# A change to a kernel

A Trainium2 kernel in Tile. Each change is traced through the code before it is run; then its result is given, and at the end why.

## The inputs

The reference program's inputs, by name, type and shape:

~~~text
x: float32 [1, 384, 384, 128]
L0_conv_norm_g: float32 [128]
L0_conv_norm_b: float32 [128]
L0_conv_Wl: float32 [128, 128]
L0_conv_bl: float32 [128]
L0_conv_Wlg: float32 [128, 128]
L0_conv_blg: float32 [128]
L0_conv_Wr: float32 [128, 128]
L0_conv_br: float32 [128]
L0_conv_Wrg: float32 [128, 128]
L0_conv_brg: float32 [128]
L0_conv_onorm_g: float32 [128]
L0_conv_onorm_b: float32 [128]
L0_conv_Wout: float32 [128, 128]
L0_conv_bout: float32 [128]
L0_conv_Wg: float32 [128, 128]
L0_conv_bg: float32 [128]
L1_conv_W_left: float32 [128, 128]
L1_conv_b_left: float32 [128]
L1_conv_W_right: float32 [128, 128]
L1_conv_b_right: float32 [128]
L1_conv_W_gate: float32 [128, 128]
L1_conv_b_gate: float32 [128]
L1_conv_W_eq: float32 [128, 128]
L1_conv_b_eq: float32 [128]
L1_conv_W_out: float32 [128, 128]
L1_conv_b_out: float32 [128]
L1_conv_ln_scale: float32 [128]
L1_conv_ln_bias: float32 [128]
~~~

## The kernel

This version passes the check below.

~~~python
from contextlib import ExitStack
import concourse.bass as bass
import concourse.tile as tile
from concourse import mybir
from concourse.masks import make_identity
from concourse._compat import with_exitstack
F32 = mybir.dt.float32
AF = mybir.ActivationFunctionType
ALU = mybir.AluOpType
PSUM = bass.MemoryType.PSUM
DRAM = bass.MemoryType.DRAM
P = 128
EPS = 1e-5
@with_exitstack
def triangle_then_gated_row_kernel(ctx: ExitStack, tc: tile.TileContext, a: dict, out: bass.AP):
    nc = tc.nc
    x = a["x"].rearrange("b i j c -> (b i) j c")
    y = out.rearrange("b i j c -> (b i) j c")
    N, _, C = x.shape
    H = a["L0_conv_Wl"].shape[1]
    assert C == P and H == P and N % P == 0
    NB = N // P
    G = 64
    NG = N // G
    XR = 16
    RG = 4
    cpool = ctx.enter_context(tc.tile_pool(name="const", bufs=1))
    dpool = ctx.enter_context(tc.tile_pool(name="scratch", bufs=1, space=DRAM))
    lr_d = dpool.tile([H, N, N, 2], F32, name="lr_d")
    core_d = dpool.tile([N, H, N], F32, name="core_d")
    def const(shape, name):
        return cpool.tile(shape, F32, tag=name, name=name)
    def load(dst, src):
        nc.sync.dma_start(out=dst, in_=src)
    def column(name):
        t = const([P, 1], "col_" + name)
        load(t, a[name].rearrange("(p o) -> p o", o=1))
        return t
    def matrix(name):
        t = const([P, P], "mat_" + name)
        load(t, a[name])
        return t
    ident = const([P, P], "ident")
    make_identity(nc, ident)
    avg = const([P, P], "avg")
    nc.vector.memset(avg, 1.0 / P)
    mhalf = const([P, XR], "mhalf")
    nc.vector.memset(mhalf, -0.5)
    wcat = const([P, 4 * H], "wcat")
    bcat = const([1, 4 * H], "bcat")
    for n, (w, b) in enumerate((("Wl", "bl"), ("Wr", "br"), ("Wlg", "blg"), ("Wrg", "brg"))):
        load(wcat[:, n * H:(n + 1) * H], a["L0_conv_" + w])
        load(bcat[:, n * H:(n + 1) * H], a["L0_conv_" + b].rearrange("(o h) -> o h", o=1))
    g0, b0 = column("L0_conv_norm_g"), column("L0_conv_norm_b")
    go, bo = column("L0_conv_onorm_g"), column("L0_conv_onorm_b")
    wout0, bout0 = matrix("L0_conv_Wout"), column("L0_conv_bout")
    wg0, bg0 = matrix("L0_conv_Wg"), column("L0_conv_bg")
    wleft, bleft = matrix("L1_conv_W_left"), column("L1_conv_b_left")
    weq, beq = matrix("L1_conv_W_eq"), column("L1_conv_b_eq")
    wright, bright = matrix("L1_conv_W_right"), column("L1_conv_b_right")
    wgate, bgate = matrix("L1_conv_W_gate"), column("L1_conv_b_gate")
    wout1, bout1 = matrix("L1_conv_W_out"), column("L1_conv_b_out")
    lns, lnb = const([P, C], "lns"), const([P, C], "lnb")
    load(lns, a["L1_conv_ln_scale"].partition_broadcast(P))
    load(lnb, a["L1_conv_ln_bias"].partition_broadcast(P))
    wz = const([P, 4 * H], "wz")
    wc = const([P, C], "wc")
    bz = const([P, 1], "bz")
    with tc.tile_pool(name="prep", bufs=1) as pp, tc.tile_pool(name="prep_ps", bufs=1, space=PSUM) as ps:
        d = pp.tile([P, 1], F32, name="d")
        nc.vector.tensor_sub(d, b0, g0)
        m1 = pp.tile([P, P], F32, name="m1")
        nc.vector.tensor_scalar(m1, avg, d, None, ALU.mult)
        p1 = ps.tile([P, 4 * H], F32, name="p1")
        nc.tensor.matmul(p1, lhsT=m1, rhs=wcat, start=True, stop=False)
        nc.tensor.matmul(p1, lhsT=avg[0:1, :], rhs=bcat, start=False, stop=True)
        nc.vector.scalar_tensor_tensor(wz, wcat, g0, p1, ALU.mult, ALU.add)
        m2 = pp.tile([P, P], F32, name="m2")
        nc.vector.tensor_scalar(m2, avg, go, -1.0, ALU.mult, ALU.mult)
        p2 = ps.tile([P, C], F32, name="p2")
        nc.tensor.matmul(p2, lhsT=m2, rhs=wout0, start=True, stop=True)
        nc.vector.scalar_tensor_tensor(wc, wout0, go, p2, ALU.mult, ALU.add)
        p3 = ps.tile([P, 1], F32, name="p3")
        nc.tensor.matmul(p3, lhsT=wout0, rhs=bo, start=True, stop=True)
        nc.vector.tensor_add(bz, p3, bout0)
        nc.vector.tensor_add(wleft, wleft, weq)
        nc.vector.tensor_add(bleft, bleft, beq)
        nc.vector.tensor_scalar(bright, bright, float(N), None, ALU.mult)
    with tc.tile_pool(name="p1x", bufs=3) as xp, tc.tile_pool(name="p1lr", bufs=2) as lrp, \
         tc.tile_pool(name="p1w", bufs=3) as wp, \
         tc.tile_pool(name="p1t", bufs=2, space=PSUM) as tps, \
         tc.tile_pool(name="p1p", bufs=3, space=PSUM) as pps:
        chunks = [(ig, kb, c) for ig in range(NG) for kb in range(NB) for c in range(G // XR)]
        loaded = {}
        def load_chunk(n):
            if n < len(chunks):
                ig, kb, c = chunks[n]
                i0 = ig * G + c * XR
                xt = xp.tile([P, XR, C], F32, tag="xt", name="xt")
                load(xt, x[i0:i0 + XR, kb * P:(kb + 1) * P, :].rearrange("i k c -> k i c"))
                loaded[n] = xt
        load_chunk(0)
        load_chunk(1)
        lr = None
        for n, (ig, kb, c) in enumerate(chunks):
            load_chunk(n + 2)
            xt = loaded.pop(n)
            if c == 0:
                lr = lrp.tile([P, H, G, 2], F32, tag="lr", name="lr")
            st = wp.tile([P, XR, 6], F32, tag="st", name="st")
            mv = wp.tile([P, XR, 2], F32, tag="mv", name="mv")
            rs = wp.tile([P, XR], F32, tag="rs", name="rs")
            for r in range(XR):
                nc.vector.bn_stats(st[:, r, :], xt[:, r, :])
                nc.vector.bn_aggr(mv[:, r, :], st[:, r, :])
            nc.gpsimd.tensor_scalar(rs, mv[:, :, 1], EPS, 1.0, ALU.add, ALU.mult)
            nc.gpsimd.tensor_tensor(rs, rs, mhalf[:, :XR], ALU.pow)
            for q in range(XR // 4):
                z = wp.tile([P, 4, C], F32, tag="z", name="z")
                pt = tps.tile([P, 4, P], F32, tag="pt", name="pt")
                for r in range(4):
                    rr = 4 * q + r
                    nc.vector.tensor_scalar(
                        z[:, r, :], xt[:, rr, :], mv[:, rr, 0:1], rs[:, rr:rr + 1],
                        ALU.subtract, ALU.mult,
                    )
                    nc.tensor.transpose(pt[:, r, :], z[:, r, :], ident)
                zt = wp.tile([P, 4, P], F32, tag="zt", name="zt")
                nc.scalar.activation(zt, pt, AF.Identity, bias=1.0)
                for h2 in range(2):
                    pr = pps.tile([P, 2, 4 * H], F32, tag="pr", name="pr")
                    for r in range(2):
                        nc.tensor.matmul(pr[:, r, :], lhsT=zt[:, 2 * h2 + r, :], rhs=wz, start=True, stop=True)
                    sg = wp.tile([P, 2, 2 * H], F32, tag="sg", name="sg")
                    nc.scalar.activation(sg, pr[:, :, 2 * H:], AF.Sigmoid)
                    i0 = c * XR + 4 * q + 2 * h2
                    nc.vector.tensor_tensor(
                        lr[:, :, i0:i0 + 2, :].rearrange("k h i s -> k i s h"),
                        pr[:, :, :2 * H].rearrange("k i (s h) -> k i s h", s=2),
                        sg.rearrange("k i (s h) -> k i s h", s=2),
                        ALU.mult,
                    )
            if c == G // XR - 1:
                nc.sync.dma_start(
                    out=lr_d[:, kb * P:(kb + 1) * P, ig * G:(ig + 1) * G, :].rearrange("h k i s -> k h (i s)"),
                    in_=lr.rearrange("k h i s -> k h (i s)"),
                )
    with tc.tile_pool(name="p2in", bufs=4) as inp, tc.tile_pool(name="p2out", bufs=3) as op, \
         tc.tile_pool(name="p2ps", bufs=2, space=PSUM) as ps:
        loaded = {}
        def load_h(h):
            if h < H:
                t = inp.tile([P, NB, N, 2], F32, tag="lrh", name="lrh")
                load(t.rearrange("p b i s -> p b (i s)"), lr_d[h].rearrange("(b p) i s -> p b (i s)", p=P))
                loaded[h] = t
        for h in range(3):
            load_h(h)
        for h in range(H):
            load_h(h + 3)
            t = loaded.pop(h)
            pc = ps.tile([P, NB, 512], F32, tag="pc", name="pc")
            ct = op.tile([P, NB, N], F32, tag="ct", name="ct")
            for ib in range(NB):
                for kb in range(NB):
                    nc.tensor.matmul(
                        pc[:, ib, :N], lhsT=t[:, kb, ib * P:(ib + 1) * P, 0], rhs=t[:, kb, :, 1],
                        start=(kb == 0), stop=(kb == NB - 1),
                    )
                if ib % 2 == 0:
                    nc.vector.tensor_copy(ct[:, ib, :], pc[:, ib, :N])
                else:
                    nc.scalar.copy(ct[:, ib, :], pc[:, ib, :N])
            nc.sync.dma_start(out=core_d[:, h, :].rearrange("(b p) j -> p b j", p=P), in_=ct)
    with tc.tile_pool(name="p3in", bufs=3) as inp, tc.tile_pool(name="p3out", bufs=2) as op, \
         tc.tile_pool(name="p3w", bufs=3) as wp, tc.tile_pool(name="p3s", bufs=4) as sp, \
         tc.tile_pool(name="p3ps", bufs=8, space=PSUM) as ps:
        def bank(name):
            return ps.tile([P, 512], F32, tag="bank", name=name)
        def work(name):
            return wp.tile([P, N], F32, tag=name, name=name)
        def norm_stats(src):
            st = sp.tile([P, NB, 6], F32, tag="st", name="st")
            mv = sp.tile([P, NB, 2], F32, tag="mv", name="mv")
            rs = sp.tile([P, NB], F32, tag="rs", name="rs")
            for b in range(NB):
                nc.vector.bn_stats(st[:, b, :], src[:, b * P:(b + 1) * P])
                nc.vector.bn_aggr(mv[:, b, :], st[:, b, :])
            nc.gpsimd.tensor_scalar(rs, mv[:, :, 1], EPS, 1.0, ALU.add, ALU.mult)
            nc.gpsimd.tensor_tensor(rs, rs, mhalf[:, :NB], ALU.pow)
            return mv, rs
        loaded = {}
        def load_rows(i0):
            if i0 < N:
                xt = inp.tile([P, RG, NB, C], F32, tag="xt", name="xt")
                load(xt, x[i0:i0 + RG].rearrange("i (b p) c -> p i b c", p=P))
                ct = inp.tile([P, RG, N], F32, tag="ct", name="ct")
                load(ct, core_d[i0:i0 + RG].rearrange("i h j -> h i j"))
                loaded[i0] = xt, ct
        def row(xt, ct, yt):
            pxt, pcn, pr = bank("pxt"), bank("pcn"), bank("pr")
            for b in range(NB):
                s = slice(b * P, (b + 1) * P)
                nc.tensor.transpose(pxt[:, s], xt[:, b, :], ident)
                nc.tensor.transpose(pcn[:, s], ct[:, s], ident)
            for b in range(NB):
                s = slice(b * P, (b + 1) * P)
                nc.tensor.matmul(pr[:, s], lhsT=ct[:, s], rhs=wc, start=True, stop=True)
            xT = work("xT")
            sums = sp.tile([P, 2], F32, tag="sums", name="sums")
            nc.scalar.activation(xT, pxt[:, :N], AF.Identity, accum_out=sums[:, 0:1])
            pg = bank("pg")
            nc.tensor.matmul(pg[:, :N], lhsT=wg0, rhs=xT, start=True, stop=True)
            gT = work("gT")
            nc.scalar.activation(gT, pg[:, :N], AF.Sigmoid, bias=bg0)
            mv, rs = norm_stats(pcn)
            v = work("v")
            pvt = bank("pvt")
            for b in range(NB):
                s = slice(b * P, (b + 1) * P)
                nc.scalar.activation(v[:, s], pr[:, s], AF.Identity, scale=rs[:, b:b + 1])
                nc.tensor.transpose(pvt[:, s], v[:, s], ident)
            gz = work("gz")
            nc.vector.scalar_tensor_tensor(
                gz, pvt[:, :N], bz, gT, ALU.add, ALU.mult, accum_out=sums[:, 1:2]
            )
            x1T = work("x1T")
            nc.gpsimd.tensor_tensor(x1T, gz, xT, ALU.add)
            tot = sp.tile([P, 1], F32, tag="tot", name="tot")
            nc.gpsimd.tensor_tensor(tot, sums[:, 0:1], sums[:, 1:2], ALU.add)
            pl, pg2, psum = bank("pl"), bank("pg2"), bank("psum")
            nc.tensor.matmul(psum[:, 0:1], lhsT=wright, rhs=tot, start=True, stop=True)
            nc.tensor.matmul(pg2[:, :N], lhsT=wgate, rhs=x1T, start=True, stop=True)
            nc.tensor.matmul(pl[:, :N], lhsT=wleft, rhs=x1T, start=True, stop=True)
            rsum = sp.tile([P, 1], F32, tag="rsum", name="rsum")
            nc.vector.tensor_add(rsum, psum[:, 0:1], bright)
            wo = wp.tile([P, C], F32, tag="wo", name="wo")
            nc.gpsimd.tensor_scalar(wo, wout1, rsum, 1.0, ALU.mult, ALU.mult)
            g2 = work("g2")
            nc.scalar.activation(g2, pg2[:, :N], AF.Sigmoid, bias=bgate)
            u = work("u")
            nc.vector.scalar_tensor_tensor(u, pl[:, :N], bleft, g2, ALU.add, ALU.mult)
            res = work("res")
            nc.gpsimd.tensor_scalar(res, x1T, bout1, 1.0, ALU.add, ALU.mult)
            py = bank("py")
            for b in range(NB):
                s = slice(b * P, (b + 1) * P)
                nc.tensor.matmul(py[:, s], lhsT=u[:, s], rhs=wo, start=True, stop=False)
                nc.tensor.matmul(py[:, s], lhsT=res[:, s], rhs=ident, start=False, stop=True, is_transpose=True)
            mv, rs = norm_stats(py)
            nm = sp.tile([P, NB], F32, tag="nm", name="nm")
            nc.vector.scalar_tensor_tensor(nm, mv[:, :, 0], -1.0, rs, ALU.mult, ALU.mult)
            for b in range(NB):
                s = slice(b * P, (b + 1) * P)
                nc.scalar.activation(yt[:, b, :], py[:, s], AF.Identity, bias=nm[:, b:b + 1], scale=rs[:, b:b + 1])
            nc.gpsimd.tensor_tensor(yt, yt, lns.unsqueeze(1).to_broadcast([P, NB, C]), ALU.mult)
            nc.gpsimd.tensor_tensor(yt, yt, lnb.unsqueeze(1).to_broadcast([P, NB, C]), ALU.add)
        load_rows(0)
        load_rows(RG)
        for i0 in range(0, N, RG):
            load_rows(i0 + 2 * RG)
            xt, ct = loaded.pop(i0)
            yt = op.tile([P, RG, NB, C], F32, tag="yt", name="yt")
            for r in range(RG):
                row(xt[:, r], ct[:, r], yt[:, r])
            nc.sync.dma_start(out=y[i0:i0 + RG].rearrange("i (b p) c -> p i b c", p=P), in_=yt)
_INS = [
    "x",
    "L0_conv_norm_g", "L0_conv_norm_b", "L0_conv_Wl", "L0_conv_bl", "L0_conv_Wlg", "L0_conv_blg",
    "L0_conv_Wr", "L0_conv_br", "L0_conv_Wrg", "L0_conv_brg", "L0_conv_onorm_g", "L0_conv_onorm_b",
    "L0_conv_Wout", "L0_conv_bout", "L0_conv_Wg", "L0_conv_bg",
    "L1_conv_W_left", "L1_conv_b_left", "L1_conv_W_right", "L1_conv_b_right", "L1_conv_W_gate",
    "L1_conv_b_gate", "L1_conv_W_eq", "L1_conv_b_eq", "L1_conv_W_out", "L1_conv_b_out",
    "L1_conv_ln_scale", "L1_conv_ln_bias",
]
def kernel(**inputs):
    import numpy as np
    import concourse.bacc as bacc
    from concourse.bass_utils import run_bass_kernel_spmd
    nc = bacc.Bacc("TRN2", target_bir_lowering=False, num_devices=1)
    arrays, aps = {}, {}
    for name in _INS:
        v = np.ascontiguousarray(inputs[name])
        arrays[f"in_{name}_dram"] = v
        aps[name] = nc.dram_tensor(f"in_{name}_dram", v.shape, mybir.dt.from_np(v.dtype), kind="ExternalInput").ap()
    out = nc.dram_tensor("out_0_dram", inputs["x"].shape, F32, kind="ExternalOutput").ap()
    with tile.TileContext(nc) as tc:
        triangle_then_gated_row_kernel(tc, aps, out)
    r = run_bass_kernel_spmd(nc, [arrays], core_ids=[0])
    return r.results[0]["out_0_dram"]
~~~

## The check

Each version is built for the chip and then run in the instruction-level simulator with its race detector on. The run must end, and the outputs must be finite and agree with the reference within bounds. A version can fail by a data race, a semaphore race, a deadlock, NaN or inf, wrong values, a read of memory that it has not written, or a refusal by the build. The simulator fills memory that was never written with NaN and refuses most reads of bytes that still belong to an earlier tile. Tile gives a tile its slot at its first write; tiles of one tag take their slots in the order in which the code first writes them, while other ready work may be reordered; a deadlock over slots is found when the kernel is built. The race detector takes semaphore waits and drains, with what follows from them, as order. Queue order serves between TensorE's matmuls and transposes, except in the row-tile case below; on another engine it does not order a compute instruction's write after an earlier compute instruction's read, whatever the distance. It also counts as data races, when nothing orders them, two engines on one PSUM bank and 32-partition quadrant, reads included; two matmuls from different row tiles of one tiling mode into one bank and quadrant; and two Pool instructions in which different Q7 cores both read or both write the same 16 partitions, the cores being counted from each operand's start partition. A wait on an engine's compute instruction covers its earlier compute instructions. Most reads of SBUF or PSUM bytes last written under another tensor's name are refused, padding included.

## Change 1, to the kernel above

~~~diff
--- before.py
+++ after.py
@@ -91,7 +91,8 @@
          tc.tile_pool(name="p1t", bufs=2, space=PSUM) as tps, \
          tc.tile_pool(name="p1p", bufs=3, space=PSUM) as pps:
         chunks = [(ig, kb, c) for ig in range(NG) for kb in range(NB) for c in range(G // XR)]
-        loaded = {}
+        NQ = XR // 4
+        loaded, normed = {}, {}
         def load_chunk(n):
             if n < len(chunks):
                 ig, kb, c = chunks[n]
@@ -99,52 +100,69 @@
                 xt = xp.tile([P, XR, C], F32, tag="xt", name="xt")
                 load(xt, x[i0:i0 + XR, kb * P:(kb + 1) * P, :].rearrange("i k c -> k i c"))
                 loaded[n] = xt
-        load_chunk(0)
-        load_chunk(1)
-        lr = None
-        for n, (ig, kb, c) in enumerate(chunks):
-            load_chunk(n + 2)
-            xt = loaded.pop(n)
-            if c == 0:
-                lr = lrp.tile([P, H, G, 2], F32, tag="lr", name="lr")
-            st = wp.tile([P, XR, 6], F32, tag="st", name="st")
-            mv = wp.tile([P, XR, 2], F32, tag="mv", name="mv")
-            rs = wp.tile([P, XR], F32, tag="rs", name="rs")
-            for r in range(XR):
-                nc.vector.bn_stats(st[:, r, :], xt[:, r, :])
+        lr = {}
+        def stats(n, q):
+            if q == 0:
+                normed[n] = [wp.tile(s, F32, tag=t, name=t) for t, s in
+                             (("st", [P, XR, 6]), ("mv", [P, XR, 2]), ("rs", [P, XR]))]
+            st, mv, rs = normed[n]
+            for r in range(4 * q, 4 * q + 4):
+                nc.vector.bn_stats(st[:, r, :], loaded[n][:, r, :])
                 nc.vector.bn_aggr(mv[:, r, :], st[:, r, :])
-            nc.gpsimd.tensor_scalar(rs, mv[:, :, 1], EPS, 1.0, ALU.add, ALU.mult)
-            nc.gpsimd.tensor_tensor(rs, rs, mhalf[:, :XR], ALU.pow)
-            for q in range(XR // 4):
-                z = wp.tile([P, 4, C], F32, tag="z", name="z")
-                pt = tps.tile([P, 4, P], F32, tag="pt", name="pt")
-                for r in range(4):
-                    rr = 4 * q + r
-                    nc.vector.tensor_scalar(
-                        z[:, r, :], xt[:, rr, :], mv[:, rr, 0:1], rs[:, rr:rr + 1],
-                        ALU.subtract, ALU.mult,
-                    )
-                    nc.tensor.transpose(pt[:, r, :], z[:, r, :], ident)
-                zt = wp.tile([P, 4, P], F32, tag="zt", name="zt")
-                nc.scalar.activation(zt, pt, AF.Identity, bias=1.0)
-                for h2 in range(2):
-                    pr = pps.tile([P, 2, 4 * H], F32, tag="pr", name="pr")
-                    for r in range(2):
-                        nc.tensor.matmul(pr[:, r, :], lhsT=zt[:, 2 * h2 + r, :], rhs=wz, start=True, stop=True)
-                    sg = wp.tile([P, 2, 2 * H], F32, tag="sg", name="sg")
-                    nc.scalar.activation(sg, pr[:, :, 2 * H:], AF.Sigmoid)
-                    i0 = c * XR + 4 * q + 2 * h2
-                    nc.vector.tensor_tensor(
-                        lr[:, :, i0:i0 + 2, :].rearrange("k h i s -> k i s h"),
-                        pr[:, :, :2 * H].rearrange("k i (s h) -> k i s h", s=2),
-                        sg.rearrange("k i (s h) -> k i s h", s=2),
-                        ALU.mult,
-                    )
-            if c == G // XR - 1:
+            if q == NQ - 1:
+                nc.gpsimd.tensor_scalar(rs, mv[:, :, 1], EPS, 1.0, ALU.add, ALU.mult)
+                nc.gpsimd.tensor_tensor(rs, rs, mhalf[:, :XR], ALU.pow)
+        def front(n, q):
+            xt, (_, mv, rs) = loaded[n], normed[n]
+            z = wp.tile([P, 4, C], F32, tag="z", name="z")
+            pt = tps.tile([P, 4, P], F32, tag="pt", name="pt")
+            for r in range(4):
+                rr = 4 * q + r
+                nc.vector.tensor_scalar(
+                    z[:, r, :], xt[:, rr, :], mv[:, rr, 0:1], rs[:, rr:rr + 1], ALU.subtract, ALU.mult
+                )
+                nc.tensor.transpose(pt[:, r, :], z[:, r, :], ident)
+            zt = wp.tile([P, 4, P], F32, tag="zt", name="zt")
+            nc.scalar.activation(zt, pt, AF.Identity, bias=1.0)
+            return zt
+        def back(n, q, zt):
+            ig, kb, c = chunks[n]
+            if c == 0 and q == 0:
+                lr[ig, kb] = lrp.tile([P, H, G, 2], F32, tag="lr", name="lr")
+            t = lr[ig, kb]
+            for h2 in range(2):
+                pr = pps.tile([P, 2, 4 * H], F32, tag="pr", name="pr")
+                for r in range(2):
+                    nc.tensor.matmul(pr[:, r, :], lhsT=zt[:, 2 * h2 + r, :], rhs=wz, start=True, stop=True)
+                sg = wp.tile([P, 2, 2 * H], F32, tag="sg", name="sg")
+                nc.scalar.activation(sg, pr[:, :, 2 * H:], AF.Sigmoid)
+                i0 = c * XR + 4 * q + 2 * h2
+                nc.vector.tensor_tensor(
+                    t[:, :, i0:i0 + 2, :].rearrange("k h i s -> k i s h"),
+                    pr[:, :, :2 * H].rearrange("k i (s h) -> k i s h", s=2),
+                    sg.rearrange("k i (s h) -> k i s h", s=2),
+                    ALU.mult,
+                )
+            if c == G // XR - 1 and q == NQ - 1:
                 nc.sync.dma_start(
                     out=lr_d[:, kb * P:(kb + 1) * P, ig * G:(ig + 1) * G, :].rearrange("h k i s -> k h (i s)"),
-                    in_=lr.rearrange("k h i s -> k h (i s)"),
-                )
+                    in_=lr.pop((ig, kb)).rearrange("k h i s -> k h (i s)"),
+                )
+        for n in range(3):
+            load_chunk(n)
+        steps = [(n, q) for n in range(len(chunks)) for q in range(NQ)]
+        for k in range(NQ + 1):
+            stats(*steps[k])
+        zt = front(*steps[0])
+        for k, (n, q) in enumerate(steps):
+            ahead = front(*steps[k + 1]) if k + 1 < len(steps) else None
+            back(n, q, zt)
+            if k + NQ + 1 < len(steps):
+                stats(*steps[k + NQ + 1])
+            zt = ahead
+            if q == NQ - 1:
+                del loaded[n], normed[n]
+                load_chunk(n + 3)
     with tc.tile_pool(name="p2in", bufs=4) as inp, tc.tile_pool(name="p2out", bufs=3) as op, \
          tc.tile_pool(name="p2ps", bufs=2, space=PSUM) as ps:
         loaded = {}
@@ -171,24 +189,17 @@
                 else:
                     nc.scalar.copy(ct[:, ib, :], pc[:, ib, :N])
             nc.sync.dma_start(out=core_d[:, h, :].rearrange("(b p) j -> p b j", p=P), in_=ct)
-    with tc.tile_pool(name="p3in", bufs=3) as inp, tc.tile_pool(name="p3out", bufs=2) as op, \
+    with tc.tile_pool(name="p3in", bufs=3) as inp, tc.tile_pool(name="p3out", bufs=3) as op, \
          tc.tile_pool(name="p3w", bufs=3) as wp, tc.tile_pool(name="p3s", bufs=4) as sp, \
-         tc.tile_pool(name="p3ps", bufs=8, space=PSUM) as ps:
+         tc.tile_pool(name="p3ps", bufs=4, space=PSUM) as ps, \
+         tc.tile_pool(name="p3ps2", bufs=2, space=PSUM) as ps2:
         def bank(name):
             return ps.tile([P, 512], F32, tag="bank", name=name)
         def work(name):
             return wp.tile([P, N], F32, tag=name, name=name)
-        def norm_stats(src):
-            st = sp.tile([P, NB, 6], F32, tag="st", name="st")
-            mv = sp.tile([P, NB, 2], F32, tag="mv", name="mv")
-            rs = sp.tile([P, NB], F32, tag="rs", name="rs")
-            for b in range(NB):
-                nc.vector.bn_stats(st[:, b, :], src[:, b * P:(b + 1) * P])
-                nc.vector.bn_aggr(mv[:, b, :], st[:, b, :])
-            nc.gpsimd.tensor_scalar(rs, mv[:, :, 1], EPS, 1.0, ALU.add, ALU.mult)
-            nc.gpsimd.tensor_tensor(rs, rs, mhalf[:, :NB], ALU.pow)
-            return mv, rs
-        loaded = {}
+        cols = [slice(b * P, (b + 1) * P) for b in range(NB)]
+        loaded, rows = {}, {}
+        yts = {}
         def load_rows(i0):
             if i0 < N:
                 xt = inp.tile([P, RG, NB, C], F32, tag="xt", name="xt")
@@ -196,73 +207,106 @@
                 ct = inp.tile([P, RG, N], F32, tag="ct", name="ct")
                 load(ct, core_d[i0:i0 + RG].rearrange("i h j -> h i j"))
                 loaded[i0] = xt, ct
-        def row(xt, ct, yt):
-            pxt, pcn, pr = bank("pxt"), bank("pcn"), bank("pr")
+        def block_stats(mv, src):
+            st = sp.tile([P, NB, 6], F32, tag="st", name="st")
             for b in range(NB):
-                s = slice(b * P, (b + 1) * P)
-                nc.tensor.transpose(pxt[:, s], xt[:, b, :], ident)
-                nc.tensor.transpose(pcn[:, s], ct[:, s], ident)
-            for b in range(NB):
-                s = slice(b * P, (b + 1) * P)
-                nc.tensor.matmul(pr[:, s], lhsT=ct[:, s], rhs=wc, start=True, stop=True)
-            xT = work("xT")
-            sums = sp.tile([P, 2], F32, tag="sums", name="sums")
-            nc.scalar.activation(xT, pxt[:, :N], AF.Identity, accum_out=sums[:, 0:1])
-            pg = bank("pg")
-            nc.tensor.matmul(pg[:, :N], lhsT=wg0, rhs=xT, start=True, stop=True)
-            gT = work("gT")
-            nc.scalar.activation(gT, pg[:, :N], AF.Sigmoid, bias=bg0)
-            mv, rs = norm_stats(pcn)
-            v = work("v")
-            pvt = bank("pvt")
-            for b in range(NB):
-                s = slice(b * P, (b + 1) * P)
-                nc.scalar.activation(v[:, s], pr[:, s], AF.Identity, scale=rs[:, b:b + 1])
-                nc.tensor.transpose(pvt[:, s], v[:, s], ident)
-            gz = work("gz")
-            nc.vector.scalar_tensor_tensor(
-                gz, pvt[:, :N], bz, gT, ALU.add, ALU.mult, accum_out=sums[:, 1:2]
-            )
-            x1T = work("x1T")
-            nc.gpsimd.tensor_tensor(x1T, gz, xT, ALU.add)
-            tot = sp.tile([P, 1], F32, tag="tot", name="tot")
-            nc.gpsimd.tensor_tensor(tot, sums[:, 0:1], sums[:, 1:2], ALU.add)
-            pl, pg2, psum = bank("pl"), bank("pg2"), bank("psum")
-            nc.tensor.matmul(psum[:, 0:1], lhsT=wright, rhs=tot, start=True, stop=True)
-            nc.tensor.matmul(pg2[:, :N], lhsT=wgate, rhs=x1T, start=True, stop=True)
-            nc.tensor.matmul(pl[:, :N], lhsT=wleft, rhs=x1T, start=True, stop=True)
-            rsum = sp.tile([P, 1], F32, tag="rsum", name="rsum")
-            nc.vector.tensor_add(rsum, psum[:, 0:1], bright)
-            wo = wp.tile([P, C], F32, tag="wo", name="wo")
-            nc.gpsimd.tensor_scalar(wo, wout1, rsum, 1.0, ALU.mult, ALU.mult)
-            g2 = work("g2")
-            nc.scalar.activation(g2, pg2[:, :N], AF.Sigmoid, bias=bgate)
-            u = work("u")
-            nc.vector.scalar_tensor_tensor(u, pl[:, :N], bleft, g2, ALU.add, ALU.mult)
-            res = work("res")
-            nc.gpsimd.tensor_scalar(res, x1T, bout1, 1.0, ALU.add, ALU.mult)
-            py = bank("py")
-            for b in range(NB):
-                s = slice(b * P, (b + 1) * P)
-                nc.tensor.matmul(py[:, s], lhsT=u[:, s], rhs=wo, start=True, stop=False)
-                nc.tensor.matmul(py[:, s], lhsT=res[:, s], rhs=ident, start=False, stop=True, is_transpose=True)
-            mv, rs = norm_stats(py)
-            nm = sp.tile([P, NB], F32, tag="nm", name="nm")
-            nc.vector.scalar_tensor_tensor(nm, mv[:, :, 0], -1.0, rs, ALU.mult, ALU.mult)
-            for b in range(NB):
-                s = slice(b * P, (b + 1) * P)
-                nc.scalar.activation(yt[:, b, :], py[:, s], AF.Identity, bias=nm[:, b:b + 1], scale=rs[:, b:b + 1])
-            nc.gpsimd.tensor_tensor(yt, yt, lns.unsqueeze(1).to_broadcast([P, NB, C]), ALU.mult)
-            nc.gpsimd.tensor_tensor(yt, yt, lnb.unsqueeze(1).to_broadcast([P, NB, C]), ALU.add)
+                nc.vector.bn_stats(st[:, b, :], src[:, cols[b]])
+                nc.vector.bn_aggr(mv[:, b, :], st[:, b, :])
+        def tick(t):
+            r0, r1, r2, r3, r4 = (rows.get(t - d) for d in range(5))
+            mv = sp.tile([P, 2, NB, 2], F32, tag="mv", name="mv")
+            rs = sp.tile([P, 2, NB], F32, tag="rs", name="rs")
+            if r1:
+                pg = bank("pg")
+                nc.tensor.matmul(pg[:, :N], lhsT=wg0, rhs=r1["xT"], start=True, stop=True)
+                gT = work("gT")
+                nc.scalar.activation(gT, pg[:, :N], AF.Sigmoid, bias=bg0)
+            if r3:
+                py = ps2.tile([P, 512], F32, tag="py", name="py")
+                for s in cols:
+                    nc.tensor.matmul(py[:, s], lhsT=r3["u"][:, s], rhs=r3["wo"], start=True, stop=False)
+                    nc.tensor.matmul(
+                        py[:, s], lhsT=r3["res"][:, s], rhs=ident, start=False, stop=True, is_transpose=True
+                    )
+                block_stats(mv[:, 1], py)
+                r3.update(py=py, mv=mv, rs=rs)
+            if r2:
+                pl, pg2 = bank("pl"), bank("pg2")
+                nc.tensor.matmul(pl[:, N:N + 1], lhsT=wright, rhs=r2["tot"], start=True, stop=True)
+                nc.tensor.matmul(pg2[:, :N], lhsT=wgate, rhs=r2["x1T"], start=True, stop=True)
+                nc.tensor.matmul(pl[:, :N], lhsT=wleft, rhs=r2["x1T"], start=True, stop=True)
+                g2 = work("g2")
+                nc.scalar.activation(g2, pg2[:, :N], AF.Sigmoid, bias=bgate)
+                rsum = sp.tile([P, 1], F32, tag="rsum", name="rsum")
+                nc.vector.tensor_add(rsum, pl[:, N:N + 1], bright)
+                wo = wp.tile([P, C], F32, tag="wo", name="wo")
+                nc.gpsimd.tensor_scalar(wo, wout1, rsum, 1.0, ALU.mult, ALU.mult)
+                res = work("res")
+                nc.vector.tensor_scalar(res, r2["x1T"], bout1, None, ALU.add)
+                u = work("u")
+                nc.vector.scalar_tensor_tensor(u, pl[:, :N], bleft, g2, ALU.add, ALU.mult)
+                r2.update(u=u, wo=wo, res=res)
+            if r0:
+                pxt, pcn = bank("pxt"), bank("pcn")
+                pr = ps2.tile([P, 512], F32, tag="pr", name="pr")
+                for b, s in enumerate(cols):
+                    nc.tensor.transpose(pcn[:, s], r0["c"][:, s], ident)
+                for b, s in enumerate(cols):
+                    nc.tensor.transpose(pxt[:, s], r0["x"][:, b, :], ident)
+                for s in cols:
+                    nc.tensor.matmul(pr[:, s], lhsT=r0["c"][:, s], rhs=wc, start=True, stop=True)
+                xT = work("xT")
+                sums = sp.tile([P, 2], F32, tag="sums", name="sums")
+                nc.scalar.activation(xT, pxt[:, :N], AF.Identity, accum_out=sums[:, 0:1])
+                block_stats(mv[:, 0], pcn)
+                r0.update(xT=xT, sums=sums, pr=pr, rs0=rs)
+            lo, hi = (0 if r0 else 1), (2 if r3 else 1)
+            if lo < hi:
+                nc.gpsimd.tensor_scalar(rs[:, lo:hi], mv[:, lo:hi, :, 1], EPS, 1.0, ALU.add, ALU.mult)
+                nc.gpsimd.tensor_tensor(
+                    rs[:, lo:hi], rs[:, lo:hi], mhalf[:, :(hi - lo) * NB].rearrange("p (a b) -> p a b", b=NB), ALU.pow
+                )
+            if r1:
+                v = work("v")
+                pvt = bank("pvt")
+                for b, s in enumerate(cols):
+                    nc.scalar.activation(v[:, s], r1["pr"][:, s], AF.Identity, scale=r1["rs0"][:, 0, b:b + 1])
+                    nc.tensor.transpose(pvt[:, s], v[:, s], ident)
+                gz, x1T = work("gz"), work("x1T")
+                tot = sp.tile([P, 1], F32, tag="tot", name="tot")
+                nc.vector.scalar_tensor_tensor(
+                    gz, pvt[:, :N], bz, gT, ALU.add, ALU.mult, accum_out=r1["sums"][:, 1:2]
+                )
+                nc.vector.tensor_add(x1T, gz, r1["xT"])
+                nc.vector.tensor_add(tot, r1["sums"][:, 0:1], r1["sums"][:, 1:2])
+                r1.update(x1T=x1T, tot=tot)
+            if r4:
+                mv4, rs4, yt = r4["mv"][:, 1], r4["rs"][:, 1], r4["y"]
+                nm = sp.tile([P, NB], F32, tag="nm", name="nm")
+                nc.vector.scalar_tensor_tensor(nm, mv4[:, :, 0], -1.0, rs4, ALU.mult, ALU.mult)
+                for b, s in enumerate(cols):
+                    nc.scalar.activation(
+                        yt[:, b, :], r4["py"][:, s], AF.Identity, bias=nm[:, b:b + 1], scale=rs4[:, b:b + 1]
+                    )
+                nc.gpsimd.tensor_tensor(yt, yt, lns.unsqueeze(1).to_broadcast([P, NB, C]), ALU.mult)
+                nc.gpsimd.tensor_tensor(yt, yt, lnb.unsqueeze(1).to_broadcast([P, NB, C]), ALU.add)
         load_rows(0)
         load_rows(RG)
-        for i0 in range(0, N, RG):
-            load_rows(i0 + 2 * RG)
-            xt, ct = loaded.pop(i0)
-            yt = op.tile([P, RG, NB, C], F32, tag="yt", name="yt")
-            for r in range(RG):
-                row(xt[:, r], ct[:, r], yt[:, r])
-            nc.sync.dma_start(out=y[i0:i0 + RG].rearrange("i (b p) c -> p i b c", p=P), in_=yt)
+        for t in range(N + 4):
+            if t < N:
+                r = t % RG
+                if r == 0:
+                    load_rows(t + 2 * RG)
+                    xt, ct = loaded.pop(t)
+                    yt = op.tile([P, RG, NB, C], F32, tag="yt", name="yt")
+                    yts[t] = yt
+                rows[t] = {"x": xt[:, r], "c": ct[:, r], "y": yt[:, r]}
+            tick(t)
+            done = t - 4
+            rows.pop(done, None)
+            if done >= 0 and done % RG == RG - 1:
+                i0 = done - RG + 1
+                nc.sync.dma_start(out=y[i0:i0 + RG].rearrange("i (b p) c -> p i b c", p=P), in_=yts.pop(i0))
 _INS = [
     "x",
     "L0_conv_norm_g", "L0_conv_norm_b", "L0_conv_Wl", "L0_conv_bl", "L0_conv_Wlg", "L0_conv_blg",
~~~

### Trace

1. Hunks in order.
 - Phase 1 setup: `NQ = XR // 4` (4) and dict `normed`.
 - Phase 1 body: the chunk loop becomes `stats`, `front`, `back`. Pools `p1x`, `p1w`, `p1t`, `p1p`, `p1lr` keep their tags and bufs. `stats` runs five steps ahead, `front` one, and loads three chunks.
 - Phase 3 pools: `p3out` goes 2 to 3; `p3ps` goes 8 to 4 (tag `bank`); new `p3ps2` has bufs=2 with tags `py` and `pr`.
 - `norm_stats` goes away; `block_stats` and shared `mv` [P,2,NB,2] and `rs` [P,2,NB] arrive.
 - `row` becomes `tick(t)`, five stages deep. `psum` moves into column N of `pl`; `res`, `x1T`, `tot` move from Pool to VectorE.
 - Driver: `range(N + 4)`, with dicts `rows` and `yts`.

2. Phase 1, are loads present before `stats` reads them? Chunks 0, 1, 2 are loaded first. The pre-loop calls cover steps 0..4, which are (0,0)..(0,3) and (1,0). At k=3 the call is `stats(*steps[8])` = (2,0), and chunk 2 is loaded. In general k=4n+3 asks for (n+2,0), loaded at the end of chunk n-1. Chunk n+3 is loaded at the end of k=4n+3 and first read at k=4n+7. At the end, `if k + NQ + 1 < len(steps)` and `if n < len(chunks)` stop both.

3. Is `rs` complete before `front` takes it? `front(1,0)` is called at k=3. `stats(1,3)` is step 7, called at k=2, and it issues both Pool instructions under `if q == NQ - 1`. All 16 columns of `mv` are written by then: columns 0..3 before the loop, the others at k=0,1,2. Each `front` reads only its own chunk's `mv` and `rs`. No NaN column is reached.

4. Slots in phase 1. Tag `xt`: the write for n+3 needs the slot of n. The last reader of n is `front(n,3)`, called at k=4n+2; the load comes at k=4n+3. Tags `st`, `mv`, `rs`: chunk n+2 starts at k=4n+3, when only n+1 is still needed, against three slots. `zt`: the current one plus `ahead`, two of three. `pt`: its only reader is the activation in the same `front`. `lr` is first written in `back` at c=0, q=0, after the preceding group's last write and DMA have been coded. Executed in program order, no tag overflows, and tags are granted in that same order, so no slot cycle forms. PSUM: `pr` is 4 KiB, two banks, times 3 = 6, plus `pt` 2, total 8.

5. Do late closures pick up a rebound name? `loaded` and `wp` are rebound in later phases, but `stats`, `front`, `load_chunk` are not called after phase 1. The in-phase names are the ones they see. `lr.pop((ig, kb))` occurs at c=3, q=3, once per pair, after the last multiply has taken `t`.

6. Phase 3 banks: `bank` is 4 banks, `py` 2, `pr` 2, total 8. Each `[P, 512]` fp32 is one 2 KiB bank. First writes of `bank` in a middle tick: pg, pl, pg2, pcn, pxt, pvt. When pcn is written, the coded readers of pg (`gT`), pg2 (`g2`), pl (`rsum`, `u`) already precede it. pcn and pxt are live together; pvt joins them at most. No `bank` tile crosses a tick. Four slots suffice.

7. Tiles that do cross ticks. `pr` written at tick t is read at t+1 in the r1 block, which follows the r0 block that writes the new `pr`: two live, two slots. `py` written in r3 is read at t+1 by r4, after the new `py`: again exactly two. A third is never required, since r4's reads are coded before the next tick's write. `xT`: two live of three. `x1T` is written in r1 after r2 has read the older one. `u`, `wo`, `res` are rewritten in r2 after r3 has read them. `sums`, `mv`, `rs`: two live of four.

8. Unwritten halves of `mv` and `rs`? Ticks 0..2: r3 is None, lo=0, hi=1, and only half 0 is read. Middle: `block_stats(mv[:, 1], py)` and `block_stats(mv[:, 0], pcn)` both precede the Pool reads of `mv[:, lo:hi, :, 1]`. Ticks N..N+2: lo=1, hi=2. Tick N+3: lo=hi=1, skipped; `mv` and `rs` are named but never written or read, so no slot is asked for. `r4["mv"]` is the tile stored by that row's r3 tick, and `rs0` is that of its r0 tick. `mhalf` has 16 columns, and 2·NB is at most 8 for N ≤ 512.

9. Column N of `pl`. The matmul into `pl[:, N:N + 1]` is followed by one into `pl[:, :N]` with start in the same bank. Does the second destroy the first? The Trainium skill's PSUM page states that a first-matmul flag clears written bits over the bank, never data, and nothing later accumulates into column N. `rsum` therefore reads intact bytes. TensorE completes matmuls in order, and the VectorE read follows both through Tile's bank-level dependency. The column exists only for N < 512. The printed inputs give `x` as [1, 384, 384, 128], so N is 384 here; the code asserts only that N is a multiple of 128. At N=512 the slice would leave the tile. This stays a risk only for other shapes.

10. Engine legality. `x1T` and `tot` on VectorE read SBUF, all from partition 0. `res` uses `bout1` [P,1] with one operation. `gz` and `u` have one PSUM tensor input each. Pool's remaining operands in `tick` (`rs`, `mv`, `mhalf`, `wo`, `wout1`, `rsum`, `yt`, `lns`, `lnb`) are SBUF. Pool's in-place `pow` covers the same partitions per core as the instruction before it. Shapes agree: `[P, hi-lo, NB]` on all three.

11. `py` keeps its pairs: a matmul with start, then the identity transpose into the same columns. Block 1's start clears bits after block 0 has finished, so no open group is disturbed. The reads of `py` by `block_stats` and later by ScalarE are same-tile accesses, ordered by Tile.

12. Inputs and outputs. `xt`/`ct` for rows 12..15 are loaded at t=4; rows 0..3 last read theirs at tick 3. `yt` of rows 0..3 is written at ticks 4..7, and its DMA follows at t=7 (done=3, i0=0). The last DMA is at t=N+3, done=N-1. `rows.pop(t-4)` follows `tick`, so r4 is present when used. Three slots cover the two live `yt`.

13. Arithmetic: the row sum, `bright`, `nm`, the gate and the residual are formed from the same terms as before. No value changes beyond rounding.

14. Weighing: no certain fault appears. The tightest new lifetimes are `py` and `pr` with two slots each, closed by r4 and r1 being coded before the next tick's write. The riskiest new access is `pl[:, N:N + 1]`, closed by the `[P, 512]` bank for any N below 512 and by bits, not data, being cleared. The forecast is a pass.

Verdict before the run: it passes the check (chance of passing: 88 in 100).

### Result

The version passed the check.

## Why change 1 passed

A near version read memory that it had not written, or went out of bounds:

~~~text
RuntimeError: Attempt to read data for sbuf tensor rs_248 (id: 52) accessed memory that's uninitialized
~~~

From that version to this one:

~~~diff
--- before.py
+++ after.py
@@ -103,6 +103,4 @@
         lr = {}
         def stats(n, q):
-            if n >= len(chunks):
-                return
             if q == 0:
                 normed[n] = [wp.tile(s, F32, tag=t, name=t) for t, s in
@@ -153,12 +151,13 @@
         for n in range(3):
             load_chunk(n)
-        for q in range(NQ):
-            stats(0, q)
         steps = [(n, q) for n in range(len(chunks)) for q in range(NQ)]
+        for k in range(NQ + 1):
+            stats(*steps[k])
         zt = front(*steps[0])
         for k, (n, q) in enumerate(steps):
             ahead = front(*steps[k + 1]) if k + 1 < len(steps) else None
             back(n, q, zt)
-            stats(n + 1, q)
+            if k + NQ + 1 < len(steps):
+                stats(*steps[k + NQ + 1])
             zt = ahead
             if q == NQ - 1:
~~~

`front` takes `rs[:, rr:rr + 1]` as a scalar, but `stats` writes `rs` only under `if q == NQ - 1`. All four `stats` calls of a chunk must therefore be issued before that chunk's first `front`. `front(1,0)` is issued at k=3. In this version `stats(1,3)` is step 7, issued at k=2 by `stats(*steps[k + NQ + 1])`. `for k in range(NQ + 1)` supplies steps 0 to 4, so none is skipped.

The near version called `stats(n + 1, q)` after `back(n, q, zt)`. At k=3 it therefore issued `front(1,0)` first and the writers of chunk 1's `rs` afterwards. Columns 0 to 3 of `mv` were already filled; `rs` held nothing. The message names `rs_248` as uninitialized. It does not name the reader, which is likely the `tensor_scalar` that makes `z`. Phase 3 also has an `rs`, but its lines do not differ between the two versions.

The rule comes from the code and the message: Tile orders a read after writes already coded, and cannot order it after a write coded later. The check's simulator refuses the unwritten bytes. With the `stats` call left after `front` and `back` in the loop body, five steps of lead is the smallest that serves: with four, `stats(1,3)` would be issued at k=3, after `front(1,0)`. The result on a chip was not run.

The trace in hindsight. The forecast was right. Step 3 decided it: it asked whether `rs` is complete before `front` takes it, and placed `stats(1,3)` at k=2 against `front(1,0)` at k=3. That is exactly the order the near version lacked. Step 14 named `pl[:, N:N + 1]` as the riskiest access, while the near version broke at the access that step 3 had already closed. Step 9 rested on N, which is 384 by the printed shape of `x`; the pass is for that shape, and `pl[:, N:N + 1]` needs N below 512. It leaves N=512 not run.

To carry over. When a loop is software-pipelined and a per-chunk value is written only in the last of several partial calls, number the calls and check that this last call is issued before the first consumer of that chunk, at the first chunk boundary inside the loop.
